# Cross-attention main loop: value matmuls regrouped by context tile, with new semaphore counts for staging, accumulator copy and probability slots

A Trainium2 kernel in raw Bass, reviewed for correctness before it was run.

## The reference

~~~python
import numpy as np
import jax
import jax.numpy as jnp
def _softmax(x, axis=-1):
    return jax.nn.softmax(x, axis=axis)
def _gelu(x):
    return jax.nn.gelu(x, approximate=True)
def _silu(x):
    return jax.nn.silu(x)
def _sigmoid(x):
    return jax.nn.sigmoid(x)
def _layernorm(x, axis=-1, eps=1e-05):
    m = jnp.mean(x, axis=axis, keepdims=True)
    v = jnp.var(x, axis=axis, keepdims=True)
    return (x - m) / jnp.sqrt(v + eps)
def _scatter_add(tgt, idx, src, axis=0):
    return tgt.at[idx].add(src)
def _segment_sum(src, seg, n):
    return jax.ops.segment_sum(src, seg, n)
kernel_name = 'mk_decoder_postln_d1_seqx_r8_d9b96c'
def setup_inputs(seed: int=0):
    np.random.seed(seed)
    _w = jnp.asarray
    def _rec_inputs():
        import jax
        import jax.numpy as jnp
        _rk = jax.random.key(seed)
        x = 0.0003765 + 1 * jax.random.normal(jax.random.fold_in(_rk, 1), (1, 1024, 128), jnp.float32)
        _lenS = 1024 - jax.random.randint(jax.random.fold_in(_rk, 7), (1,), 0, max(1, 1024 // 4) + 1, jnp.int32)
        _lenS2 = 6404 - jax.random.randint(jax.random.fold_in(_rk, 8), (1,), 0, max(1, 6404 // 4) + 1, jnp.int32)
        _ctx_1024P = jax.random.normal(jax.random.fold_in(_rk, 11), (1, 16, 128), jnp.float32)
        _ctx_1024c = jax.random.dirichlet(jax.random.fold_in(_rk, 511), 0.3 * jnp.ones((16,), jnp.float32), (1, 6404))
        _ctx_1024t = jnp.einsum('bsk,bkd->bsd', _ctx_1024c, _ctx_1024P)
        _ctx_1024t = _ctx_1024t * jax.lax.rsqrt(jnp.mean(jnp.square(_ctx_1024t)) + 1e-12) * 0.953939
        ctx_1024 = -0.000292821 + 1.00034 * (_ctx_1024t + 0.3 * jax.random.normal(jax.random.fold_in(_rk, 611), (1, 6404, 128), jnp.float32))
        return (x, ctx_1024)
    x, ctx_1024 = _rec_inputs()
    def _L0_attn_setup():
        import jax, jax.numpy as jnp
        import numpy as np
        B, T, D, R = (4, 256, 128, 32)
        key = jax.random.key(seed)
        kx, ku = jax.random.split(key)
        x = jax.random.normal(kx, (B, T, D), dtype=jnp.float32)
        U = jax.random.normal(ku, (D, R), dtype=jnp.float32) * 0.05
        return {'x': x, 'U': U}
    _L0_attn_all = _L0_attn_setup()
    _L0_attn_in = {k: v for k, v in _L0_attn_all.items() if k in ('U',)}
    del _L0_attn_all
    def _L0_xattn_setup():
        import jax, jax.numpy as jnp
        import numpy as np
        B, S, D, H = (2, 256, 128, 16)
        DEPTH = D // H
        def _split_heads(x):
            b, s, _ = x.shape
            return x.reshape(b, s, H, DEPTH).transpose(0, 2, 1, 3)
        key = jax.random.key(seed)
        ks = jax.random.split(key, 11)
        scale = 1.0 / np.sqrt(D)
        inp = {'v': jax.random.normal(ks[0], (B, S, D), jnp.float32), 'k': jax.random.normal(ks[1], (B, S, D), jnp.float32), 'q': jax.random.normal(ks[2], (B, S, D), jnp.float32), 'Wq': jax.random.normal(ks[3], (D, D), jnp.float32) * scale, 'bq': jnp.zeros((D,), jnp.float32), 'Wk': jax.random.normal(ks[4], (D, D), jnp.float32) * scale, 'bk': jnp.zeros((D,), jnp.float32), 'Wv': jax.random.normal(ks[5], (D, D), jnp.float32) * scale, 'bv': jnp.zeros((D,), jnp.float32), 'Wo': jax.random.normal(ks[6], (D, D), jnp.float32) * scale, 'bo': jnp.zeros((D,), jnp.float32)}
        return inp
    _L0_xattn_all = _L0_xattn_setup()
    _L0_xattn_in = {k: v for k, v in _L0_xattn_all.items() if k in ('Wq', 'bq', 'Wk', 'bk', 'Wv', 'bv', 'Wo', 'bo')}
    del _L0_xattn_all
    def _L0_ffn_setup():
        import jax, jax.numpy as jnp
        import numpy as np
        QMAX = 127.0
        def _ste_round(v):
            return v + jax.lax.stop_gradient(jnp.round(v) - v)
        def _act_fake_quant(x, clip_factor):
            scale = jax.nn.sigmoid(clip_factor) * jnp.max(jnp.abs(x)) / QMAX
            return jnp.clip(_ste_round(x / scale), -QMAX - 1.0, QMAX) * scale
        def _weight_fake_quant(w):
            scale = jnp.max(jnp.abs(w), axis=1, keepdims=True) / QMAX
            return jnp.clip(_ste_round(w / scale), -QMAX - 1.0, QMAX) * scale
        key = jax.random.key(seed)
        k1, k2, k3, k4 = jax.random.split(key, 4)
        B, S, H, I = (8, 1024, 128, 352)
        return {'x': jax.random.normal(k1, (B, S, H), dtype=jnp.float32), 'clip_x': jnp.full((1,), 4.0, dtype=jnp.float32), 'clip_down': jnp.full((1,), 4.0, dtype=jnp.float32), 'w_gate': jax.random.normal(k2, (I, H), dtype=jnp.float32) * 0.02, 'w_up': jax.random.normal(k3, (I, H), dtype=jnp.float32) * 0.02, 'w_down': jax.random.normal(k4, (H, I), dtype=jnp.float32) * 0.02}
    _L0_ffn_all = _L0_ffn_setup()
    _L0_ffn_in = {k: v for k, v in _L0_ffn_all.items() if k in ('clip_x', 'clip_down', 'w_gate', 'w_up', 'w_down')}
    del _L0_ffn_all
    return {'x': x, 'ctx_1024': ctx_1024, 'L0_attn_U': _L0_attn_in['U'], 'L0_xattn_Wq': _L0_xattn_in['Wq'], 'L0_xattn_bq': _L0_xattn_in['bq'], 'L0_xattn_Wk': _L0_xattn_in['Wk'], 'L0_xattn_bk': _L0_xattn_in['bk'], 'L0_xattn_Wv': _L0_xattn_in['Wv'], 'L0_xattn_bv': _L0_xattn_in['bv'], 'L0_xattn_Wo': _L0_xattn_in['Wo'], 'L0_xattn_bo': _L0_xattn_in['bo'], 'L0_ffn_clip_x': _L0_ffn_in['clip_x'], 'L0_ffn_clip_down': _L0_ffn_in['clip_down'], 'L0_ffn_w_gate': _L0_ffn_in['w_gate'], 'L0_ffn_w_up': _L0_ffn_in['w_up'], 'L0_ffn_w_down': _L0_ffn_in['w_down']}
def reference(x, ctx_1024, L0_attn_U, L0_xattn_Wq, L0_xattn_bq, L0_xattn_Wk, L0_xattn_bk, L0_xattn_Wv, L0_xattn_bv, L0_xattn_Wo, L0_xattn_bo, L0_ffn_clip_x, L0_ffn_clip_down, L0_ffn_w_gate, L0_ffn_w_up, L0_ffn_w_down):
    import jax
    import jax.numpy as jnp
    def _L0_attn_ref(x, U):
        import jax, jax.numpy as jnp
        import numpy as np
        B, T, D, R = (4, 256, 128, 32)
        y = jnp.einsum('btd,dr->btr', x, U)
        n = jnp.sum(y * y, axis=-1)
        cross = jnp.einsum('btr,bjr->btj', y, y)
        dist_sq = n[:, :, None] + n[:, None, :] - 2.0 * cross
        attn = jax.nn.softmax(-dist_sq, axis=-1)
        return jnp.einsum('btj,bjd->btd', attn, x)
    def _L0_xattn_ref(v, k, q, Wq, bq, Wk, bk, Wv, bv, Wo, bo):
        import jax, jax.numpy as jnp
        import numpy as np
        B, S, D, H = (2, 256, 128, 16)
        DEPTH = D // H
        def _split_heads(x):
            b, s, _ = x.shape
            return x.reshape(b, s, H, DEPTH).transpose(0, 2, 1, 3)
        qh = _split_heads(q @ Wq + bq)
        kh = _split_heads(k @ Wk + bk)
        vh = _split_heads(v @ Wv + bv)
        logits = jnp.einsum('bhsd,bhtd->bhst', qh, kh) / jnp.sqrt(jnp.asarray(DEPTH, qh.dtype))
        attn = jax.nn.softmax(logits, axis=-1)
        out = jnp.einsum('bhst,bhtd->bhsd', attn, vh)
        out = out.transpose(0, 2, 1, 3).reshape(out.shape[0], -1, D)
        return out @ Wo + bo
    def _L0_ffn_ref(x, clip_x, clip_down, w_gate, w_up, w_down):
        import jax, jax.numpy as jnp
        import numpy as np
        QMAX = 127.0
        def _ste_round(v):
            return v + jax.lax.stop_gradient(jnp.round(v) - v)
        def _act_fake_quant(x, clip_factor):
            scale = jax.nn.sigmoid(clip_factor) * jnp.max(jnp.abs(x)) / QMAX
            return jnp.clip(_ste_round(x / scale), -QMAX - 1.0, QMAX) * scale
        def _weight_fake_quant(w):
            scale = jnp.max(jnp.abs(w), axis=1, keepdims=True) / QMAX
            return jnp.clip(_ste_round(w / scale), -QMAX - 1.0, QMAX) * scale
        xq = _act_fake_quant(x, clip_x[0])
        gate = jnp.einsum('bsh,ih->bsi', xq, _weight_fake_quant(w_gate))
        up = jnp.einsum('bsh,ih->bsi', xq, _weight_fake_quant(w_up))
        h = _act_fake_quant(jax.nn.silu(gate) * up, clip_down[0])
        return jnp.einsum('bsi,hi->bsh', h, _weight_fake_quant(w_down))
    x = _layernorm(x + _L0_attn_ref(x, L0_attn_U), axis=-1)
    x = _layernorm(x + _L0_xattn_ref(ctx_1024, ctx_1024, x, L0_xattn_Wq, L0_xattn_bq, L0_xattn_Wk, L0_xattn_bk, L0_xattn_Wv, L0_xattn_bv, L0_xattn_Wo, L0_xattn_bo), axis=-1)
    x = _layernorm(x + _L0_ffn_ref(x, L0_ffn_clip_x, L0_ffn_clip_down, L0_ffn_w_gate, L0_ffn_w_up, L0_ffn_w_down), axis=-1)
    return x
_drawn_inputs = setup_inputs
def setup_inputs(seed=0):
    import zlib
    import numpy as np
    out = dict(_drawn_inputs(seed))
    spreads = {'L0_xattn_bq': (0.0, 0.361),
     'L0_xattn_bk': (0.0, 0.8),
     'L0_xattn_bv': (0.0, 0.1),
     'L0_xattn_bo': (0.0, 0.1)}
    factors = {'L0_attn_U': 8.0, 'L0_ffn_w_gate': 5.444, 'L0_ffn_w_up': 5.072, 'L0_ffn_w_down': 5.159}
    for name, (base, spread) in spreads.items():
        noise = np.random.default_rng([zlib.crc32(name.encode()), seed]).standard_normal(out[name].shape)
        drawn = base * np.exp(spread * noise) if base else spread * noise
        out[name] = jnp.asarray(drawn.astype(out[name].dtype))
    for name, factor in factors.items():
        out[name] = (out[name] * factor).astype(out[name].dtype)
    return out
~~~

## The kernel before

This version passed the check below.

Parts that the change does not touch are left out, as marked.

~~~python
from contextlib import ExitStack
import concourse.bass as bass
from concourse import mybir
F32 = mybir.dt.float32
BF16 = mybir.dt.bfloat16
I32 = mybir.dt.int32
ALU = mybir.AluOpType
ACT = mybir.ActivationFunctionType
AX = mybir.AxisListType
P = 128
D = 128
R = 32
T = 1024
TQ = T // P
HQ = 512
S = 6404
NT = -(-S // P)
LAST = S - (NT - 1) * P
CT = 3
NC = NT // CT
CK = CT * P
H = 16
DH = D // H
G = 4
NG = H // G
KR = 96
BU = 3
BPC = CT * G // BU
NP = 4
AHEAD = 3
PHASES = NG * (T // HQ)
LAST_UNITS = (CT - 1) * G + 1
LAST_BPC = LAST_UNITS // BU
BPP = (NC - 1) * BPC + LAST_BPC
HALF = NG * BPP
BLOCKS = PHASES * BPP
I = 352
IT = -(-I // P)
ISPANS = [(P, 0, 2), (I - 2 * P, 2, 3)]
EPS = 1e-5
QMAX = 127.0
ROUND = 1.5 * 2.0 ** 23
SCORE_LIMIT = 60.0
SCALE = float(DH) ** -0.5
assert NT == NC * CT and BPC == NP and NC % 4 == 1 and LAST <= P // G
assert LAST_UNITS % BU == 0 and HALF % NP == 0 and BLOCKS % (2 * NP) == 0
def decoder_layer(nc, x, ctx_in, U, Wq, bq, Wk, bk, Wv, bv, Wo, bo, clip_x, clip_down,
                  w_gate, w_up, w_down, out, score_limit=SCORE_LIMIT):
    stack = ExitStack()
    with stack:
        def sb(name, shape, dt=F32):
            return stack.enter_context(nc.sbuf_tensor(name, shape, dt))
        def sem(name):
            return stack.enter_context(nc.semaphore(name))
        k_parts_dram = nc.dram_tensor("k_parts_dram", [NC, 3, P, CK], BF16, kind="Internal")
        q_parts_dram = nc.dram_tensor("q_parts_dram", [2, 3, P, HQ], BF16, kind="Internal")
        shift_dram = nc.dram_tensor("shift_dram", [2, NG, 3, G, HQ], BF16, kind="Internal")
        ps = stack.enter_context(nc.psum_tensor("ps", [P, 8, 512], F32))
        ACC = [6, 7]
# ... lines 60 to 95 left out
        x2 = sb("x2", [P, TQ, D])
        ctx_nat = sb("ctx_nat", [P, 4, CT, D])
        ctx_t = sb("ctx_t", [P, 2, CK])
        kf = sb("kf", [P, 2, CK])
# ... lines 100 to 186 left out
        block = stack.enter_context(nc.Block())
        def load_k(sp, slot, chunk, group, signal, counter, count):
            src = k_parts_dram[chunk, 0, group, :].rearrange("(d k) t -> d (k t)", k=G)
            offsets = [sp.snap(src.offset + a * (P * CK)) for a in range(3)]
            sp.wait_ge(counter, count)
            for a in range(3):
                sp.dma_start(k_op[32 * a:32 * a + 24, slot, :, :].rearrange("p k t -> p (k t)"),
                             bass.AP(src.tensor, offsets[a], [[0, 3]] + [list(v) for v in src.ap])
                             ).then_inc(signal, 16)
        def load_q(sp, slot, half, group_rows, group, signal, counter=None, count=None):
            src = q_parts_dram[half, 0, group_rows, :].rearrange("(d k) t -> d (k t)", k=G)
            src = bass.AP(src.tensor, sp.snap(src.offset), [[P * HQ, 3]] + [list(v) for v in src.ap])
            if counter is not None:
                sp.wait_ge(counter, count)
            for a in range(3):
                sp.dma_start(q_op[32 * a:32 * a + 24, slot, :, :].rearrange("p k t -> p (k t)"),
                             src).then_inc(signal, 16)
            sp.dma_start(q_op[24:27, slot, :, :].rearrange("p k t -> p (k t)"),
                         shift_dram[half, group].rearrange("j k t -> j (k t)")).then_inc(signal, 16)
        def general_shift_sp(sp):
            with sp.Fori(0, 2) as half:
# ... lines 208 to 262 left out
        def _(sp):
            sp.dma_start(x_nat[:], x_rows).then_inc(x_loaded, 16)
            def load_ctx(c0, k):
                sp.dma_start(ctx_nat[:, k % 4], ctx_rows[:, bass.ds((c0 + k) * CT, CT), :]
                             ).then_inc(ctx_loaded[k % 4], 16)
            def store_k(c0, k):
# ... lines 269 to 283 left out
            sp.dma_start(w_dn[:], w_down).then_inc(ffn_w_loaded, 16)
            for j, clip in enumerate((clip_x, clip_down)):
                sp.dma_start(clips[:, j:j + 1], row_bc(clip)).then_inc(ffn_w_loaded, 16)
            sp.dma_start(wo_sb[:], Wo).then_inc(wo_loaded, 16)
# ... lines 288 to 295 left out
            sp.wait_ge(ctx_turned, last - 3)
            sp.dma_start(ctx_nat[:, 0, 0:CT - 1], ctx_rows[:, last * CT:last * CT + CT - 1, :]
                         ).then_inc(ctx_loaded[0], 16)
            tail = ctx_flat[S - P // G:S, :]
            sp.dma_start(ctx_nat[:, 0, CT - 1],
                         bass.AP(tail.tensor, tail.offset, [[0, G]] + [list(v) for v in tail.ap])
                         ).then_inc(ctx_loaded[0], 16)
# ... lines 303 to 313 left out
            for a in range(3):
                src = k_parts_dram[0, a, 0:32, :].rearrange("(d k) t -> d (k t)", k=G)
                sp.dma_start(k_op[32 * a:32 * a + 24, 0, :, :].rearrange("p k t -> p (k t)"),
                             bass.AP(src.tensor, src.offset, [[0, 3]] + [list(v) for v in src.ap])
                             ).then_inc(k_loaded[0], 16)
            for c in range(NC - 5, NC - 2):
                store_k(c - c % 4, c % 4)
# ... lines 321 to 323 left out
            for c in range(NC - 2, NC):
                store_k(c - c % 4, c % 4)
            for slot in range(4):
                sp.wait_ge(k_parts_written[slot], 16 * len(range(slot, NC, 4)))
            sp.wait_ge(flag_ready, 1)
            with sp.If(sp.value_load(flag[0:1, 0:1]) > 0):
                general_shift_sp(sp)
                sp.wait_ge(shift_written, 48 * 2 * NG)
                load_q(sp, 0, 0, slice(0, 32), 0, g_q_loaded, g_turned, 2 * NG + 1)
            with sp.Fori(0, 2) as half:
                for ph in range(NG):
                    f0 = half * HALF + ph * BPP
                    even = ph % 2
                    def load(slot, before, chunk, group):
                        load_k(sp, slot, chunk, slice(32 * group, 32 * group + 32), k_loaded[slot],
                               scores_done, before + (AHEAD + 2))
                    with sp.Fori(0, NC // 2) as r:
                        load(1 - even, f0 + r * (2 * BPC), r * 2 + 1, ph)
                        load(even, f0 + r * (2 * BPC) + BPC, r * 2 + 2, ph)
                    if ph < NG - 1:
                        load_q(sp, 1 - even, half, slice(32 * ph + 32, 32 * ph + 64), ph + 1,
                               q_loaded[1 - even])
                    else:
                        with sp.If(half < 1):
                            load_q(sp, 1 - even, 1, slice(0, 32), 0, q_loaded[1 - even])
                    load(1 - even, f0 + (NC - 1) * BPC, 0, (ph + 1) % NG)
            sp.wait_ge(k_loaded[0], 48 * (4 * NC + 1))
            sp.wait_ge(dve_tail, TAIL_OUT)
            sp.dma_start(out_rows, res[:]).then_inc(out_written, 16)
            sp.wait_ge(out_written, 16)
        @block.gpsimd
        def _(pool):
            chain = Chain(pool, pool_step)
# ... lines 357 to 368 left out
            for w, turned in ((wk_sb, wk_turned), (wq_sb, wq_turned), (bias_rows, bias_turned)):
                pool.wait_ge(w_loaded, W_LOADS)
                pool.tensor_copy(turned[:].rearrange("p (g d k) -> p g d k", g=NG, k=G),
                                 w[:].rearrange("p (g k d) -> p g d k", g=NG, k=G)
                                 ).then_inc(w_turned, 1)
            def third_part(c0, k):
# ... lines 375 to 381 left out
                                          channel_multiplier=1))
            chain.step(pool.affine_select(out=last_rows[:], in_=last_rows[:], compare_op=ALU.is_ge,
                                          fill=0.0, base=P // G - 1, pattern=[[P // G, G]],
                                          channel_multiplier=-1))
            pool.memset(zeros_bf[:], 0.0)
            pool.memset(v_all[:, :, :, DH:DH + 1], 1.0)
            chain.step(pool.memset(k_op[:], 1.0))
            pool.memset(q_op[:], 0.0).then_inc(consts_ready, 1)
            pool.tensor_copy(ident_bf[:], ident[:])
            pool.memset(ones_row[:], 1.0)
            pool.memset(ones_sq[:], 1.0)
            pool.memset(v_op[:, 1], 1.0)
            pool.memset(probs[:, 2:4], 1.0).then_inc(probs_ready, 2)
            for k in range(4):
                third_part(4, k)
            with pool.Fori(2, NC // 4) as r:
                for k in range(4):
                    third_part(r * 4, k)
            third_part(NC - 1, 0)
            pool.wait_ge(wo_loaded, 32)
            pool.wait_ge(dve_setup, V_X1)
            pool.tensor_tensor(
                x1_bo[:], x1[:],
                bass.AP(bo_bc[:].tensor, bo_bc[:].offset, [list(bo_bc[:].ap[0]), [0, TQ], [1, D]]),
                ALU.add).then_inc(x1_bo_ready, 1)
        @block.scalar
        def _(act):
            chain = Chain(act, act_step)
# ... lines 410 to 417 left out
            act.activation(y_sq[:], y_rhs[0:R, :], ACT.Square).then_inc(act_setup, 1)
            def turn_ctx(c0, k, first):
                act.wait_ge(ctx_turned, c0 + (k + 1))
                if not (first and k < 2):
                    act.wait_ge(v_projected, c0 + (k - 1))
                act.activation(ctx_t[:, k % 2, :], ps[:, k % 2, 0:CK], ACT.Copy).then_inc(ctx_t_ready, 1)
            def whole(c0, k, first):
                act.wait_ge(k_projected, c0 + (k + 1))
                if not (first and k < 2):
                    act.wait_ge(k_r_ready, c0 + (k - 1))
                act.activation(kf[:, k % 2, :], ps[:, 2 + k % 2, 0:CK], ACT.Identity,
                               bias=bias_cols[:, 0:1]).then_inc(kf_ready, 1)
            def first_part(c0, k, first):
                if not first:
                    act.wait_ge(k_parts_written[k % 4], c0 * 4 + 16 * (k // 4))
                act.wait_ge(kf_ready, c0 + (k + 1))
                act.activation(k_parts[:, k % 4, 0, :], kf[:, k % 2, :], ACT.Copy
                               ).then_inc(k_hi_ready, 1)
            def second_part(c0, k):
                act.wait_ge(k_r_ready, c0 + (k + 1))
                act.activation(k_parts[:, k % 4, 1, :], kr[:, k % 4, :], ACT.Copy
                               ).then_inc(k_mid_ready, 1)
            def prepare(c0, k, first, fresh):
                if not fresh or k >= 1:
                    if first and k == 1:
                        act.wait_ge(dve_setup, V_BIAS)
                    whole(c0, k - 1, first)
                turn_ctx(c0, k, first)
                if not fresh or k >= 1:
                    first_part(c0, k - 1, first)
                if not fresh or k >= 3:
                    second_part(c0, k - 3)
# ... lines 450 to 465 left out
            act.activation(o_t[:], ps[:, 4:6, :], ACT.Copy).then_inc(act_setup, 1)
            prepare(4, 0, False, True)
            prepare(4, 1, False, True)
            act.wait_ge(dve_setup, V_VAR)
            act.activation(rstd[:], mean_var[:, :, 1], ACT.Sqrt, bias=eps_col[:]).then_inc(act_setup, 1)
            prepare(4, 2, False, True)
            act.wait_ge(pe_setup, SETUP_X1T)
            act.activation(x_t[:], ps[:, 6:8, :], ACT.Copy).then_inc(act_setup, 1)
            prepare(4, 3, False, True)
            for half in range(2):
                act.wait_ge(pe_setup, SETUP_Q + half)
# ... lines 477 to 479 left out
            with act.Fori(2, NC // 4) as r:
                for k in range(4):
                    prepare(r * 4, k, False, False)
            prepare(NC - 1, 0, False, False)
            whole(NC - 1, 0, False)
            second_part(NC - 1, -2)
            first_part(NC - 1, 0, False)
            second_part(NC - 1, -1)
            second_part(NC - 1, 0)
            act.preload_act_table(ACT.Exp)
            act.wait_ge(k_parts_ready, NC)
            with act.Fori(0, BLOCKS // (2 * NP)) as r:
                for s in range(2 * NP):
                    act.wait_ge(scores_done, r * (2 * NP) + (s + 3 + AHEAD))
                    act.activation(probs[:, s % NP], ps[:, 3 * (s % 2):3 * (s % 2) + 3, :], ACT.Exp,
                                   scale=SCALE).then_inc(probs_ready, 1)
            act.wait_ge(pe_tail, TAIL_ATT_T)
            act.activation(o_t[:], ps[:, 0:2, :], ACT.Copy).then_inc(act_tail, 1)
            act.wait_ge(dve_tail, TAIL_VAR2)
            act.activation(rstd[:], mean_var[:, :, 1], ACT.Sqrt, bias=eps_col[:]).then_inc(act_tail, 1)
            for rows, a, b in ISPANS:
                for i in range(a, b):
                    act.wait_ge(pe_tail, TAIL_GU + i)
                    act.wait_ge(dve_tail, TAIL_XQ)
                    bank = 4 * (i % 2)
                    act.activation(silu[0:rows, i, :], ps[0:rows, bank:bank + 2, :], ACT.Silu,
# ... lines 506 to 515 left out
        def normalise(dve, chain, target, source):
# ... lines 517 to 520 left out
            return last
        @block.vector
        def _(dve):
            chain = Chain(dve, dve_step)
# ... lines 525 to 533 left out
            dve.memset(att_rden[:], 1.0).then_inc(acc_free, 1)
            def split(c0, k, first):
                kk = k % 2
                dve.wait_ge(v_projected, c0 + (k + 1))
                dve.tensor_tensor(
                    v_all[:, bass.ds((c0 + k) * CT, CT), :, 0:DH],
                    ps[:, 4 + kk, 0:CK].rearrange("p (j h d) -> p j h d", j=CT, d=DH),
                    bass.AP(bv_bc[:].tensor, bv_bc[:].offset,
                            [list(bv_bc[:].ap[0]), [0, CT], [DH, H], [1, DH]]),
                    ALU.add).then_inc(v_ready, 1)
                dve.wait_ge(k_hi_ready, c0 + (k + 1))
                if not first:
                    dve.wait_ge(k_parts_ready, c0 + (k - 3))
                dve.tensor_reduce(k_abs[:, bass.ds(c0 + k, 1)], kf[:, kk, :], AX.X, ALU.max,
# ... lines 548 to 560 left out
            def ffn_weights():
# ... lines 562 to 567 left out
                for rows, a, b in ISPANS:
                    dve.tensor_scalar(w_gu_scale[0:rows, :, a:b], w_gu_max[0:rows, :, a:b], 1.0 / QMAX,
                                      None, ALU.mult)
                chain.step(dve.tensor_scalar(w_dn_s[:, 1:2], w_dn_s[:, 0:1], 1.0 / QMAX, None, ALU.mult))
                for rows, a, b in ISPANS:
                    dve.reciprocal(w_gu_inv[0:rows, :, a:b], w_gu_scale[0:rows, :, a:b])
# ... lines 574 to 577 left out
                for w, inv, _ in each:
                    last = dve.tensor_scalar(w, w, inv, QMAX, ALU.mult, ALU.min)
                chain.step(last)
                for w, _, _ in each:
                    last = dve.tensor_scalar(w, w, -QMAX - 1.0, ROUND, ALU.max, ALU.add)
                chain.step(last)
                for w, _, q in each:
                    last = dve.tensor_scalar(q, w, ROUND, None, ALU.subtract)
                dve.tensor_scalar(dn_diag[:], ident[:], w_dn_s[:, 1:2], None, ALU.mult)
                chain.step(last)
            ffn_weights()
# ... lines 589 to 600 left out
            last.then_inc(dve_setup, 1)
            split(4, 0, False)
            dve.wait_ge(act_setup, ACT_STD1)
            last = normalise(dve, chain, x1, res)
            last.then_inc(dve_setup, 1)
            split(4, 1, False)
            split(4, 2, False)
            for half in range(2):
                dve.wait_ge(act_setup, ACT_Q + half)
# ... lines 610 to 616 left out
            dve.wait_ge(act_setup, ACT_SIG)
            chain.step(dve.tensor_scalar(sig[:], sig[:], 1.0, None, ALU.add))
            chain.step(dve.reciprocal(sig[:], sig[:]))
            chain.step(dve.tensor_scalar(sig[:], sig[:], 1.0 / QMAX, None, ALU.mult))
            split(4, 3, False)
            with dve.Fori(2, NC // 4) as r:
                for k in range(4):
                    split(r * 4, k, False)
            split(NC - 1, 0, False)
            dve.wait_ge(k_r_ready, NC)
            dve.wait_ge(v_ready, NC)
            dve.tensor_reduce(kq_max[:, 0:1], k_abs[:], AX.X, ALU.max)
            chain.step(dve.tensor_reduce(kq_max[:, 1:2], q_abs[:], AX.X, ALU.max))
            dve.tensor_tensor(kq_max[:, 2:3], kq_max[:, 0:1], kq_max[:, 1:2], ALU.mult
                              ).then_inc(dve_setup, 1)
            dve.wait_ge(pe_setup, SETUP_BOUND)
            chain.step(dve.tensor_reduce(bound[:, 0:H],
                                         ps[0:1, 1, 0:D].rearrange("p (g d k) -> p g k d", d=DH, k=G),
                                         AX.X, ALU.add))
            chain.step(dve.tensor_reduce(bound[:, H:H + 1], bound[:, 0:H], AX.X, ALU.max))
            dve.tensor_scalar(flag[:], bound[:, H:H + 1], score_limit / SCALE, None, ALU.is_gt
                              ).then_inc(flag_ready, 1)
            dve.wait_ge(flag_ready, 1)
            with dve.If(dve.value_load(flag[0:1, 0:1]) > 0):
                general_shift_dve(dve)
            def stage(slot, before, tile, head):
                dve.wait_ge(values_done, before + (AHEAD + 2))
                dve.tensor_copy(
                    v_op[:, slot].rearrange("p j (h d) -> p j h d", h=G),
                    v_all[:, bass.ds(tile, CT), head:head + G, :]).then_inc(v_staged, 1)
            def copy_acc(parity, blk):
                dve.wait_ge(values_done, blk + (AHEAD + 2))
                dve.tensor_copy(acc_sb[:], ps[:, ACC[parity], :]).then_inc(acc_copied, 1)
            def divide_acc(slot, parity, count):
                dve.wait_ge(acc_turned, count)
                turned = ps[:, ACC[parity], :].rearrange("p (j k d) -> p j k d", j=4, k=G)
                dve.reciprocal(att_rden[:], turned[:, :, :, DH]).then_inc(acc_copied, 1)
                dve.wait_ge(acc_copied, 2 * count)
                rden = att_rden[:].rearrange("p j k -> p (j k)")
                dve.tensor_tensor(
                    att[:, :, bass.ds(slot, 1)].rearrange("p j o k d -> p j (o k) d"),
                    turned[:, :, :, 0:DH],
                    bass.AP(rden.tensor, rden.offset, [list(rden.ap[0]), [G, 4], [1, G], [0, DH]]),
                    ALU.mult).then_inc(acc_free, 1)
            dve.tensor_tensor(v_all[:, NT - 1].rearrange("p (g k) d -> p g k d", k=G),
                              v_all[:, NT - 1].rearrange("p (g k) d -> p g k d", k=G),
                              bass.AP(last_rows[:].tensor, last_rows[:].offset,
                                      [list(last_rows[:].ap[0]), [0, NG], [1, G], [0, DH + 1]]),
                              ALU.mult).then_inc(v_ready, 1)
            dve.wait_ge(v_ready, NC + 1)
            with dve.Fori(0, 2) as half:
                for ph in range(NG):
                    f0 = half * HALF + ph * BPP
                    even, head = ph % 2, ph * G
                    stage(even, f0 - LAST_BPC, 0, head)
                    copy_acc(1 - even, f0)
                    stage(1 - even, f0, CT, head)
                    divide_acc(half * NG + ph, 1 - even, half * NG + (ph + 1))
                    with dve.Fori(1, NC // 2) as r:
                        c = r * 2
                        stage(even, f0 + c * BPC - BPC, c * CT, head)
                        stage(1 - even, f0 + c * BPC, c * CT + CT, head)
                    stage(even, f0 + (NC - 2) * BPC, (NC - 1) * CT, head)
            copy_acc(1, BLOCKS)
            divide_acc(PHASES, 1, PHASES + 1)
            dve.wait_ge(x1_bo_ready, 1)
            for b in range(2):
                dve.wait_ge(pe_tail, TAIL_WO + b)
                last = dve.tensor_tensor(res[:, 4 * b:4 * b + 4, :].rearrange("p j d -> p (j d)"),
                                         ps[:, WO_BANKS[b], :],
                                         x1_bo[:, 4 * b:4 * b + 4, :].rearrange("p j d -> p (j d)"),
                                         ALU.add)
            chain.step(last)
            last = moments(dve, chain, res)
            last.then_inc(dve_tail, 1)
            dve.wait_ge(pe_tail, TAIL_DN_BC)
# ... lines 693 to 704 left out
            dve.wait_ge(dve_tail, TAIL_X2)
            def global_scale(column, signal):
                dve.wait_ge(pe_tail, signal)
                dve.tensor_reduce(gmax_row[:, column:column + 1], ps[0:1, 2, 0:P], AX.X, ALU.max
                                  ).then_inc(dve_tail, 1)
                dve.wait_ge(pe_tail, signal + 1)
                chain.step(dve.tensor_scalar(act_s[:, 2 * column:2 * column + 1], ps[:, 2, P:P + 1],
                                             sig[:, column:column + 1], None, ALU.mult))
                chain.step(dve.reciprocal(act_s[:, 2 * column + 1:2 * column + 2],
                                          act_s[:, 2 * column:2 * column + 1]))
# ... lines 715 to 717 left out
            dve.tensor_scalar(x2_t, ps[:, 0:2, :].rearrange("p b t -> p (b t)"), act_s[:, 1:2], QMAX,
                              ALU.mult, ALU.min)
            for rows, a, b in ISPANS:
                last = dve.tensor_scalar(gu_s[0:rows, :, a:b], w_gu_scale[0:rows, :, a:b],
                                         act_s[0:rows, 0:1], None, ALU.mult)
            chain.step(last)
            chain.step(dve.tensor_scalar(x2_t, x2_t, -QMAX - 1.0, ROUND, ALU.max, ALU.add))
            dve.tensor_scalar(xq_t[:], x2_t, ROUND, None, ALU.subtract).then_inc(dve_tail, 1)
            for rows, a, b in ISPANS:
                for i in range(a, b):
# ... lines 728 to 739 left out
            for rows, a, b in ISPANS:
                hv = h_f[0:rows, a:b, :].rearrange("p k t -> p (k t)")
                chain.step(dve.tensor_scalar(hv, hv, act_s[0:rows, 3:4], QMAX, ALU.mult, ALU.min))
                chain.step(dve.tensor_scalar(hv, hv, -QMAX - 1.0, ROUND, ALU.max, ALU.add))
                dve.tensor_scalar(hq[0:rows, a:b, :].rearrange("p k t -> p (k t)"), hv, ROUND, None,
                                  ALU.subtract).then_inc(dve_tail, 1)
            for b in range(2):
# ... lines 747 to 760 left out
        def _(pe):
# ... lines 762 to 773 left out
            pe.transpose(ps[:, 5, 0:2], bias_turned[:], ident[0:2, 0:2]).then_inc(pe_setup, 1)
            def turn(c0, k, first):
                pe.wait_ge(ctx_loaded[k % 4], c0 * 4 + 16)
                if not (first and k < 2):
# ... lines 778 to 780 left out
                last.then_inc(ctx_turned, 1)
            def project(c0, k, first):
                pe.wait_ge(ctx_t_ready, c0 + (k + 1))
                if not (first and k < 2):
                    pe.wait_ge(kf_ready, c0 + (k - 1))
                    pe.wait_ge(v_ready, c0 + (k - 1))
                pe.matmul(ps[:, 2 + k % 2, 0:CK], wk_turned[:], ctx_t[:, k % 2, :],
                          start=True, stop=True).then_inc(k_projected, 1)
                for j in range(CT):
                    last = pe.matmul(ps[:, 4 + k % 2, P * j:P * j + P],
                                     ctx_t[:, k % 2, P * j:P * j + P], wv_sb[:], start=True, stop=True)
                last.then_inc(v_projected, 1)
            def prepare(c0, k):
                turn(c0, k, False)
                project(c0, k - 1, False)
            turn(0, 0, True)
            turn(0, 1, True)
            project(0, 0, True)
            turn(0, 2, True)
            pe.wait_ge(act_setup, 1)
            pe.wait_ge(dve_setup, V_YL)
# ... lines 802 to 805 left out
            project(0, 1, True)
            turn(0, 3, True)
            pe.wait_ge(dve_setup, V_NROW)
            for j in range(TQ):
# ... lines 810 to 814 left out
            def attend(j):
                pe.wait_ge(attn_e_ready, j + 1)
                for b in range(2):
                    last = pe.matmul(ps[:, 4 + b, :], x_nat[:, j, :], attn_e[:, j, HQ * b:HQ * b + HQ],
                                     start=(j == 0), stop=(j == TQ - 1), skip_group_check=True)
                if j == TQ - 1:
                    last.then_inc(attn_o_done, 1)
# ... lines 822 to 839 left out
            last.then_inc(pe_setup, 1)
            turn(4, 0, False)
            prepare(4, 1)
            prepare(4, 2)
            pe.wait_ge(dve_setup, V_X1)
            for j in range(TQ):
                last = pe.transpose(ps[:, 6 + j // 4, P * (j % 4):P * (j % 4) + P], x1[:, j, :], ident[:])
            last.then_inc(pe_setup, 1)
            prepare(4, 3)
            pe.wait_ge(act_setup, ACT_X1T)
            for half in range(2):
                pe.matmul(ps[:, 6 + half, :], wq_turned[:], x_t[:, HQ * half:HQ * half + HQ],
                          start=True, stop=True).then_inc(pe_setup, 1)
            with pe.Fori(2, NC // 4) as r:
                for k in range(4):
                    prepare(r * 4, k)
            pe.wait_ge(act_setup, ACT_Q + 1)
            pe.wait_ge(consts_ready, 1)
            for parity, (signal, ahead) in enumerate(((values_done, AHEAD), (scores_done, AHEAD + 2))):
                pe.matmul(ps[:, ACC[parity], :], zeros_bf[:, 0:P], zeros_bf[:], start=True, stop=True,
                          skip_group_check=True).then_inc(signal, ahead)
            pe.wait_ge(ctx_loaded[0], 16 * (NC // 4) + 32)
            pe.wait_ge(ctx_t_ready, NC - 2)
            for j in range(CT):
                last = pe.transpose(ps[:, 0, P * j:P * j + P], ctx_nat[:, 0, j, :], ident[:])
            last.then_inc(ctx_turned, 1)
            project(NC - 1, -1, False)
            project(NC - 1, 0, False)
            pe.wait_ge(dve_setup, V_KQ)
            pe.transpose(ps[0:1, 1, 0:P], kq_max[:, 2:3], ident[:]).then_inc(pe_setup, 1)
            pe.wait_ge(flag_ready, 1)
            with pe.If(pe.value_load(flag[0:1, 0:1]) > 0):
                general_shift_pe(pe)
                pe.wait_ge(g_q_loaded, 64 * (2 * NG + 1))
            pe.wait_ge(v_ready, NC)
            pe.wait_ge(kf_ready, NC)
            def scores(slot, q, ph, last_chunk, s):
                for u in range(BU):
                    bank = BU * ((ph + s) % 2) + u
                    j, k = divmod(s * BU + u, G)
                    if last_chunk and j == CT - 1:
                        for k in range(G):
                            a = P // G * k
                            last = pe.matmul(ps[a:a + P // G, bank, :],
                                             k_op[0:KR, slot, k, P * j + a:P * j + a + P // G],
                                             q_op[0:KR, q, k, :], start=True, stop=True,
                                             skip_group_check=True)
                    else:
                        last = pe.matmul(ps[:, bank, :], k_op[0:KR, slot, k, P * j:P * j + P],
                                         q_op[0:KR, q, k, :], start=True, stop=True)
                last.then_inc(scores_done, 1)
            def values(slot, parity, block, last_chunk, s, first_chunk=False):
                for u in range(BU):
                    j, k = divmod(s * BU + u, G)
                    for k in range(G) if last_chunk and j == CT - 1 else (k,):
                        last = pe.matmul(ps[32 * k:32 * k + DH + 1, ACC[parity], :],
                                         v_op[:, slot, j, (DH + 1) * k:(DH + 1) * (k + 1)],
                                         probs[:, block % NP, u, :], start=first_chunk and j == 0,
                                         stop=True, skip_group_check=True)
                last.then_inc(values_done, 1)
            def chunk(ph, odd, f, v_count, next_k, new_phase=False, last_chunk=False, phase_count=None):
                slot, q = (ph + odd) % 2, ph % 2
                blocks = LAST_BPC if last_chunk else BPC
                for s in range(blocks):
                    pe.wait_ge(probs_ready, f + (s + 1))
                    scores(slot, q, ph, last_chunk, s)
                    if s == 2:
                        pe.wait_ge(v_staged, v_count)
                        if new_phase:
                            pe.wait_ge(acc_free, phase_count)
                    if s == blocks - 1:
                        pe.wait_ge(k_loaded[1 - slot], next_k)
                    block = ph * BPP + s - 2
                    if s >= 2:
                        values(slot, q, block, last_chunk, s - 2, new_phase)
                    elif new_phase:
                        values(1 - slot, 1 - q, block, True, LAST_BPC + s - 2)
                    else:
                        values(1 - slot, q, block, False, BPC + s - 2)
                if new_phase:
                    turn_acc(1 - q, phase_count)
            def turn_acc(parity, count):
                pe.wait_ge(acc_copied, 2 * count - 1)
                for j in range(4):
                    last = pe.transpose(ps[:, ACC[parity], P * j:P * j + P], acc_sb[:, P * j:P * j + P],
                                        ident[:])
                last.then_inc(acc_turned, 1)
            pe.wait_ge(k_loaded[0], 48)
            with pe.Fori(0, 2) as half:
                for ph in range(NG):
                    f0 = half * HALF + ph * BPP
                    def loads(m):
                        return half * (2 * 48 * NC) + (m // 2 + 1) * 48
                    m0 = ph * NC
                    v0 = half * (NG * NC) + m0
                    pe.wait_ge(q_loaded[ph % 2], half * 128 + (64 * (ph // 2) + 64))
                    chunk(ph, 0, f0, v0 + 1, loads(m0 + 1), new_phase=True,
                          phase_count=half * NG + (ph + 1))
                    with pe.Fori(0, NC // 4 - 1) as i:
                        for c in range(1, 5):
                            chunk(ph, c % 2, f0 + i * (4 * BPC) + c * BPC, v0 + i * 4 + (c + 1),
                                  i * 96 + loads(m0 + c + 1))
                    for c in range(NC - 4, NC):
                        chunk(ph, c % 2, f0 + c * BPC, v0 + (c + 1), loads(m0 + c + 1),
                              last_chunk=c == NC - 1)
            for s in range(2):
                pe.wait_ge(probs_ready, BLOCKS + 1 + s)
                values((PHASES * NC - 1) % 2, 1, BLOCKS + s - 2, True, LAST_BPC + s - 2)
            turn_acc(1, PHASES + 1)
            pe.wait_ge(acc_free, PHASES + 2)
            for j in range(TQ):
                half, st = divmod(j, 4)
                last = pe.transpose(ps[:, half, P * st:P * st + P],
                                    att[:, st, 1 + 4 * half:5 + 4 * half].rearrange("p g k d -> p (g k d)"),
                                    ident[:])
            last.then_inc(pe_tail, 1)
            pe.wait_ge(act_tail, 1)
            for j in range(TQ):
                last = pe.matmul(ps[:, WO_BANKS[j // 4], P * (j % 4):P * (j % 4) + P],
                                 o_t[:, P * j:P * j + P], wo_sb[:], start=True, stop=True)
# ... lines 960 to 975 left out
            for j in range(TQ):
                pe.transpose(ps[:, j // 4, P * (j % 4):P * (j % 4) + P], x2[:, j, :], ident[:])
            def spread_max(column, at, first):
                pe.wait_ge(dve_tail, at)
                pe.transpose(ps[0:1, 2, 0:P], gmax[:, column:column + 1], ident[:]).then_inc(pe_tail, 1)
                pe.wait_ge(dve_tail, at + 1)
                pe.matmul(ps[:, 2, P:P + 1], ones_row[:], gmax_row[:, first:first + 1], start=True,
                          stop=True).then_inc(pe_tail, 1)
            spread_max(0, TAIL_GM2, 0)
# ... lines 985 to 1005 left out
W_LOADS = 16 * 6
FFN_LOADS = 16 * 7
SETUP_XT, SETUP_YT, SETUP_BIAS, SETUP_NROW, SETUP_NCOL, SETUP_OT, SETUP_X1T = 1, 2, 3, 4, 5, 6, 7
SETUP_Q = 8
SETUP_BOUND = 10
# ... lines 1011 to 1013 left out
WO_BANKS = [6, 2]
TAIL_VAR2, TAIL_X2, TAIL_GM2, TAIL_XQ = 1, 7, 8, 10
TAIL_GU_FREE = 10
TAIL_GM3, TAIL_HQ, TAIL_VAR3, TAIL_OUT = 14, 17, 18, 19
ACT_STD2, ACT_SILU, ACT_STD3 = 2, 3, 6
_INS = ['x', 'ctx_1024', 'L0_attn_U', 'L0_xattn_Wq', 'L0_xattn_bq', 'L0_xattn_Wk', 'L0_xattn_bk',
        'L0_xattn_Wv', 'L0_xattn_bv', 'L0_xattn_Wo', 'L0_xattn_bo', 'L0_ffn_clip_x',
        'L0_ffn_clip_down', 'L0_ffn_w_gate', 'L0_ffn_w_up', 'L0_ffn_w_down']
def kernel(**inputs):
# ... lines 1023 to 1028 left out
    for name in _INS:
        a = _np.ascontiguousarray(inputs[name])
        arrays[f"in_{name}_dram"] = a
        args.append(nc.dram_tensor(f"in_{name}_dram", a.shape, _mybir.dt.from_np(a.dtype),
                                   kind="ExternalInput").ap())
    args.append(nc.dram_tensor("out_0_dram", (1, T, D), F32, kind="ExternalOutput").ap())
# ... lines 1035 to 1038 left out
~~~

## The change

The value matmuls of the attention loop are issued one 128-row context tile at a time, all four heads together, instead of in the three-unit blocks that the scores use. Each head then writes its own 32-partition quadrant of the accumulator bank in turn. `values_done` now counts three tiles per chunk, so staging and the accumulator copy are paced by chunk number. The accumulator transpose moves into chunk 1, and the wait for the next K chunk moves one block earlier to hide latency.

~~~diff
--- before.py
+++ after.py
@@ -26,9 +26,9 @@
 KR = 96
 BU = 3
 BPC = CT * G // BU
 NP = 4
-AHEAD = 3
+AHEAD = 5
 PHASES = NG * (T // HQ)
 LAST_UNITS = (CT - 1) * G + 1
 LAST_BPC = LAST_UNITS // BU
 BPP = (NC - 1) * BPC + LAST_BPC
@@ -335,9 +335,9 @@
                     f0 = half * HALF + ph * BPP
                     even = ph % 2
                     def load(slot, before, chunk, group):
                         load_k(sp, slot, chunk, slice(32 * group, 32 * group + 32), k_loaded[slot],
-                               scores_done, before + (AHEAD + 2))
+                               scores_done, before + AHEAD)
                     with sp.Fori(0, NC // 2) as r:
                         load(1 - even, f0 + r * (2 * BPC), r * 2 + 1, ph)
                         load(even, f0 + r * (2 * BPC) + BPC, r * 2 + 2, ph)
                     if ph < NG - 1:
@@ -390,9 +390,9 @@
             pool.tensor_copy(ident_bf[:], ident[:])
             pool.memset(ones_row[:], 1.0)
             pool.memset(ones_sq[:], 1.0)
             pool.memset(v_op[:, 1], 1.0)
-            pool.memset(probs[:, 2:4], 1.0).then_inc(probs_ready, 2)
+            pool.memset(probs[:, 1:4], 1.0).then_inc(probs_ready, 2)
             for k in range(4):
                 third_part(4, k)
             with pool.Fori(2, NC // 4) as r:
                 for k in range(4):
@@ -489,9 +489,9 @@
             act.preload_act_table(ACT.Exp)
             act.wait_ge(k_parts_ready, NC)
             with act.Fori(0, BLOCKS // (2 * NP)) as r:
                 for s in range(2 * NP):
-                    act.wait_ge(scores_done, r * (2 * NP) + (s + 3 + AHEAD))
+                    act.wait_ge(scores_done, r * (2 * NP) + (s + 1 + AHEAD))
                     act.activation(probs[:, s % NP], ps[:, 3 * (s % 2):3 * (s % 2) + 3, :], ACT.Exp,
                                    scale=SCALE).then_inc(probs_ready, 1)
             act.wait_ge(pe_tail, TAIL_ATT_T)
             act.activation(o_t[:], ps[:, 0:2, :], ACT.Copy).then_inc(act_tail, 1)
@@ -638,15 +638,15 @@
                               ).then_inc(flag_ready, 1)
             dve.wait_ge(flag_ready, 1)
             with dve.If(dve.value_load(flag[0:1, 0:1]) > 0):
                 general_shift_dve(dve)
-            def stage(slot, before, tile, head):
-                dve.wait_ge(values_done, before + (AHEAD + 2))
+            def stage(slot, m, tile, head):
+                dve.wait_ge(values_done, m * CT + 1)
                 dve.tensor_copy(
                     v_op[:, slot].rearrange("p j (h d) -> p j h d", h=G),
                     v_all[:, bass.ds(tile, CT), head:head + G, :]).then_inc(v_staged, 1)
-            def copy_acc(parity, blk):
-                dve.wait_ge(values_done, blk + (AHEAD + 2))
+            def copy_acc(parity, m):
+                dve.wait_ge(values_done, m * CT + 1)
                 dve.tensor_copy(acc_sb[:], ps[:, ACC[parity], :]).then_inc(acc_copied, 1)
             def divide_acc(slot, parity, count):
                 dve.wait_ge(acc_turned, count)
                 turned = ps[:, ACC[parity], :].rearrange("p (j k d) -> p j k d", j=4, k=G)
@@ -665,20 +665,19 @@
                               ALU.mult).then_inc(v_ready, 1)
             dve.wait_ge(v_ready, NC + 1)
             with dve.Fori(0, 2) as half:
                 for ph in range(NG):
-                    f0 = half * HALF + ph * BPP
+                    m = half * (NG * NC) + ph * NC
                     even, head = ph % 2, ph * G
-                    stage(even, f0 - LAST_BPC, 0, head)
-                    copy_acc(1 - even, f0)
-                    stage(1 - even, f0, CT, head)
+                    stage(even, m, 0, head)
+                    copy_acc(1 - even, m)
+                    stage(1 - even, m + 1, CT, head)
                     divide_acc(half * NG + ph, 1 - even, half * NG + (ph + 1))
                     with dve.Fori(1, NC // 2) as r:
-                        c = r * 2
-                        stage(even, f0 + c * BPC - BPC, c * CT, head)
-                        stage(1 - even, f0 + c * BPC, c * CT + CT, head)
-                    stage(even, f0 + (NC - 2) * BPC, (NC - 1) * CT, head)
-            copy_acc(1, BLOCKS)
+                        stage(even, m + r * 2, r * (2 * CT), head)
+                        stage(1 - even, m + r * 2 + 1, r * (2 * CT) + CT, head)
+                    stage(even, m + (NC - 1), (NC - 1) * CT, head)
+            copy_acc(1, PHASES * NC)
             divide_acc(PHASES, 1, PHASES + 1)
             dve.wait_ge(x1_bo_ready, 1)
             for b in range(2):
                 dve.wait_ge(pe_tail, TAIL_WO + b)
@@ -854,9 +853,9 @@
                 for k in range(4):
                     prepare(r * 4, k)
             pe.wait_ge(act_setup, ACT_Q + 1)
             pe.wait_ge(consts_ready, 1)
-            for parity, (signal, ahead) in enumerate(((values_done, AHEAD), (scores_done, AHEAD + 2))):
+            for parity, (signal, ahead) in enumerate(((values_done, 1), (scores_done, AHEAD))):
                 pe.matmul(ps[:, ACC[parity], :], zeros_bf[:, 0:P], zeros_bf[:], start=True, stop=True,
                           skip_group_check=True).then_inc(signal, ahead)
             pe.wait_ge(ctx_loaded[0], 16 * (NC // 4) + 32)
             pe.wait_ge(ctx_t_ready, NC - 2)
@@ -887,38 +886,35 @@
                     else:
                         last = pe.matmul(ps[:, bank, :], k_op[0:KR, slot, k, P * j:P * j + P],
                                          q_op[0:KR, q, k, :], start=True, stop=True)
                 last.then_inc(scores_done, 1)
-            def values(slot, parity, block, last_chunk, s, first_chunk=False):
-                for u in range(BU):
-                    j, k = divmod(s * BU + u, G)
-                    for k in range(G) if last_chunk and j == CT - 1 else (k,):
-                        last = pe.matmul(ps[32 * k:32 * k + DH + 1, ACC[parity], :],
-                                         v_op[:, slot, j, (DH + 1) * k:(DH + 1) * (k + 1)],
-                                         probs[:, block % NP, u, :], start=first_chunk and j == 0,
-                                         stop=True, skip_group_check=True)
+            def values(slot, ph, j, last_chunk, first=False):
+                for k in range(G):
+                    block, u = divmod(j * G + (0 if last_chunk and j == CT - 1 else k), BU)
+                    last = pe.matmul(ps[32 * k:32 * k + DH + 1, ACC[ph % 2], :],
+                                     v_op[:, slot, j, (DH + 1) * k:(DH + 1) * (k + 1)],
+                                     probs[:, (ph * BPP + block) % NP, u, :], start=first, stop=True,
+                                     skip_group_check=True)
                 last.then_inc(values_done, 1)
-            def chunk(ph, odd, f, v_count, next_k, new_phase=False, last_chunk=False, phase_count=None):
+            def chunk(ph, odd, f, v_count, next_k, new_phase=False, last_chunk=False, phase_count=None,
+                      turn=False):
                 slot, q = (ph + odd) % 2, ph % 2
-                blocks = LAST_BPC if last_chunk else BPC
-                for s in range(blocks):
+                for s in range(LAST_BPC if last_chunk else BPC):
                     pe.wait_ge(probs_ready, f + (s + 1))
                     scores(slot, q, ph, last_chunk, s)
                     if s == 2:
+                        pe.wait_ge(k_loaded[1 - slot], next_k)
+                    if s == 3:
                         pe.wait_ge(v_staged, v_count)
                         if new_phase:
                             pe.wait_ge(acc_free, phase_count)
-                    if s == blocks - 1:
-                        pe.wait_ge(k_loaded[1 - slot], next_k)
-                    block = ph * BPP + s - 2
-                    if s >= 2:
-                        values(slot, q, block, last_chunk, s - 2, new_phase)
+                        values(slot, ph, 0, False, first=new_phase)
                     elif new_phase:
-                        values(1 - slot, 1 - q, block, True, LAST_BPC + s - 2)
-                    else:
-                        values(1 - slot, q, block, False, BPC + s - 2)
-                if new_phase:
-                    turn_acc(1 - q, phase_count)
+                        values(1 - slot, (ph - 1) % NG, s, True)
+                    elif s < 2:
+                        values(1 - slot, ph, s + 1, False)
+                    elif turn:
+                        turn_acc(1 - q, phase_count)
             def turn_acc(parity, count):
                 pe.wait_ge(acc_copied, 2 * count - 1)
                 for j in range(4):
                     last = pe.transpose(ps[:, ACC[parity], P * j:P * j + P], acc_sb[:, P * j:P * j + P],
@@ -934,18 +930,20 @@
                     v0 = half * (NG * NC) + m0
                     pe.wait_ge(q_loaded[ph % 2], half * 128 + (64 * (ph // 2) + 64))
                     chunk(ph, 0, f0, v0 + 1, loads(m0 + 1), new_phase=True,
                           phase_count=half * NG + (ph + 1))
+                    chunk(ph, 1, f0 + BPC, v0 + 2, loads(m0 + 2), turn=True,
+                          phase_count=half * NG + (ph + 1))
                     with pe.Fori(0, NC // 4 - 1) as i:
-                        for c in range(1, 5):
+                        for c in range(2, 6):
                             chunk(ph, c % 2, f0 + i * (4 * BPC) + c * BPC, v0 + i * 4 + (c + 1),
                                   i * 96 + loads(m0 + c + 1))
-                    for c in range(NC - 4, NC):
+                    for c in range(NC - 3, NC):
                         chunk(ph, c % 2, f0 + c * BPC, v0 + (c + 1), loads(m0 + c + 1),
                               last_chunk=c == NC - 1)
-            for s in range(2):
-                pe.wait_ge(probs_ready, BLOCKS + 1 + s)
-                values((PHASES * NC - 1) % 2, 1, BLOCKS + s - 2, True, LAST_BPC + s - 2)
+            for j in range(CT):
+                pe.wait_ge(probs_ready, BLOCKS + min(j + 1, 2))
+                values((PHASES * NC - 1) % 2, NG - 1, j, True)
             turn_acc(1, PHASES + 1)
             pe.wait_ge(acc_free, PHASES + 2)
             for j in range(TQ):
                 half, st = divmod(j, 4)
~~~

## The check

The check is the build for the chip, then a run in the instruction-level simulator with its race detector on. The run must end, and the outputs must be finite and agree with the reference within bounds. The ways it can end:

A. it passes
B. a data race: two accesses to the same memory (SBUF, PSUM or DRAM) that nothing orders, a PSUM bank conflict among them
C. a semaphore race: a wait that different increments can meet, or an increment or clear that is not ordered with a wait and can change what the wait sees
D. deadlock or hang: instructions wait on each other for ever, whether the build finds the cycle, the simulator stops, or the run times out
E. NaN or inf turns up in an output or on the way
F. wrong values: finite, but they differ from the reference by more than the check allows
G. a read of memory that was never written or still holds another tile's data, or an access out of bounds
H. the build refuses the kernel: no space, an operand or instruction that the hardware rules do not allow, or a check of the builder such as low-precision accumulation
I. the chip stops the program with an error

## The review, before the run

Constants: NC=17, BPC=4, LAST_BPC=3, BPP=67, BLOCKS=536, PHASES=8. Let m be the global chunk number; the prologue's dummy chunk is m=-1.

**Scores and exp.** `scores_done` starts at AHEAD=5. ACT waits for f+1+5 on block f, which is the count after `scores(f)`. SP's `before + AHEAD` equals the old `before + 5`. PE waits `probs_ready >= f+1` with 2 preloaded, so exp f-2 is done before its score banks are reused. Safe.

**Probs slots.**
- Tile 0 reads blocks 0 and 1 after the wait at s=3, when exps f and f+1 are done.
- Tile 1 reads blocks 1 and 2 at the next chunk's s=0, and tile 2 reads blocks 2 and 3 at s=1. Both are ready by then.
- Each slot's last reader is issued before the scores that release its overwrite. For example, block 2 is last read before `scores(f+6)`.
- At a phase change, tiles 0, 1 and 2 of the short chunk run at s=0, 1 and 2, with the same result.
- The slot index (ph·67+block)%4 is right, because a chunk adds 4 and a half adds 268.
- The dummy tiles read slots 1, 2 and 3, which `probs[:, 1:4]` now fills.

**K loads.** The wait at s==2 needs only chunk n-1's scores, so it makes no cycle. The trips 0, 1, 2–13 and 14–16 cover 17 chunks, and `loads` and `v_count` match them.

**Accumulator flags.** Each head has its own quadrant, and `start=first` opens each quadrant once per phase. `acc_free` is waited on before those writes. Safe.

**values_done.** It starts at 1 and gets three increments per chunk, dummy included. After chunk m it stands at 1+3(m+2).
- `stage(slot, m, ...)` waits for 3m+1, which means chunk m-2 is finished. That is the last reader of the same `v_op` slot, so it is correct.
- `stage(1 - even, m + 1, ...)` waits for 3m+4, which means chunk m-1 is finished. Also correct.

**copy_acc is the least trusted place.** It reads `ps[:, ACC[parity], :]`, the previous phase's accumulator, whose last chunk is m-1. That needs 3m+4.
- The code calls `copy_acc(1 - even, m)` and waits `m * CT + 1`, which is 3m+1. That count is reached when chunk m-2 is done.
- PE issues the last chunk's three tiles later, at s=0, 1 and 2 of the new phase: `values(1 - slot, (ph - 1) % NG, s, True)`. They write the same bank.
- The old wait, `blk + (AHEAD + 2)` with `blk = f0`, covered every block of the old phase.

With numbers, at phase 1 m=17 and the copy waits for 52. Chunk 16 raises the count through 53, 54 and 55. At the end, `copy_acc(1, PHASES * NC)` waits for 409 while the final count is 412. At phase 0 the copy of bank 7 waits only for the preloaded 1, while the dummy tiles still have to write bank 7.

Nothing else orders the two. The `stage(even, m, ...)` ahead of the copy on DVE waits for the same 3m+1. In the other direction, PE's tiles at s=0..2 wait on `probs_ready`; the `k_loaded` wait there involves only SP. The first PE wait on the copy itself is `acc_copied` in `turn_acc`, in chunk 1. The `v_staged` wait at s=3 comes after those writes and counts a stage that precedes the copy.

So a DVE read and PE writes of one PSUM bank and quadrant are unordered. The Trainium skill's page "PSUM — Partial Sum Buffer" lists a TensorE write against a VectorE read of one bank and quadrant as a collision. If timing kept them apart, the copy would drop 260 of 6404 keys per phase. The race detector should report the missing order first.

**Deadlock.** The chain stage m, copy, stage m+1, turn in chunk 1, divide, stage m+2 makes progress. `acc_copied` and `acc_turned` counts agree.

Chances: A 4, B 84, C 2, D 2, E 1, F 5, G 1, H 1, I 0.

Forecast: B

## The result

The version failed with a data race.

~~~text
PsumBankConflict: PSUM bank conflict (core 0): DVE READ(ps) and the earlier PE WRITE(ps) both use PSUM bank 7, partitions 0-31, and nothing orders them: the earlier instruction is PE instruction #204 and engine DVE is only synchronized with PE instructions through #193. Two engines may not access one 2048-byte PSUM bank within the same 32-partition quadrant at the same time, reads included and whether or not their bytes overlap (here partitions 0-8 on PE and 0-127 on DVE): the bank is one single-ported RAM per partition and the hardware does not arbitrate. On trn2 the NEFF runs to completion and NRT reports TRAINIUM_NC_ERROR_TYPE_PSUM_COLLISION (NRT_EXEC_COMPLETED_WITH_ERR, code 1004), a colliding read can return corrupted data and a colliding Activation or DVE write is mostly dropped; measured for every pairing of a PE write, an Activation read or write and a DVE read or write in one block, clean across quadrants and across banks. Order the two with a semaphore wait, or put them on different banks. (neuron-cc's scheduler fences such pairs, in a pass concourse does not run; Tile serializes the accesses to each PSUM bank.)
Prior Instruction I-2214 :  PE Matmult out=[dt.float32@ps_set+3584:[[4096, 9], [1, 512]]] in=[dt.float32@probs_set+3584:[[6144, 128], [1, 512]], dt.float32@v_op_set+144:[[216, 128], [1, 9]]] start_tensor_calc=False stop_tensor_calc=True tile_size=(128, 32) tile_position=(0, 0) 
Current Instruction I-1364 : DVE TensorCopy wait:S[values_done]>=R[DVE_tmp_1359] out=[dt.float32@acc_sb_set:[[512, 128], [1, 512]]] in=[dt.float32@ps_set+3584:[[4096, 128], [1, 512]]]  update:S[acc_copied]++1
~~~

## The repair

A later version passed the same check. Against the failing version:

~~~diff
--- before.py
+++ after.py
@@ -639,19 +639,19 @@
             dve.wait_ge(flag_ready, 1)
             with dve.If(dve.value_load(flag[0:1, 0:1]) > 0):
                 general_shift_dve(dve)
             def stage(slot, m, tile, head):
                 dve.wait_ge(values_done, m * CT + 1)
                 dve.tensor_copy(
                     v_op[:, slot].rearrange("p j (h d) -> p j h d", h=G),
                     v_all[:, bass.ds(tile, CT), head:head + G, :]).then_inc(v_staged, 1)
             def copy_acc(parity, m):
-                dve.wait_ge(values_done, m * CT + 1)
+                dve.wait_ge(values_done, m * CT + (CT + 1))
                 dve.tensor_copy(acc_sb[:], ps[:, ACC[parity], :]).then_inc(acc_copied, 1)
             def divide_acc(slot, parity, count):
                 dve.wait_ge(acc_turned, count)
                 turned = ps[:, ACC[parity], :].rearrange("p (j k d) -> p j k d", j=4, k=G)
                 dve.reciprocal(att_rden[:], turned[:, :, :, DH]).then_inc(acc_copied, 1)
                 dve.wait_ge(acc_copied, 2 * count)
                 rden = att_rden[:].rearrange("p j k -> p (j k)")
                 dve.tensor_tensor(
                     att[:, :, bass.ds(slot, 1)].rearrange("p j o k d -> p j (o k) d"),
@@ -897,18 +897,20 @@
                 last.then_inc(values_done, 1)
             def chunk(ph, odd, f, v_count, next_k, new_phase=False, last_chunk=False, phase_count=None,
                       turn=False):
                 slot, q = (ph + odd) % 2, ph % 2
                 for s in range(LAST_BPC if last_chunk else BPC):
                     pe.wait_ge(probs_ready, f + (s + 1))
                     scores(slot, q, ph, last_chunk, s)
                     if s == 2:
                         pe.wait_ge(k_loaded[1 - slot], next_k)
+                        if last_chunk:
+                            pe.wait_ge(v_staged, v_count)
                     if s == 3:
                         pe.wait_ge(v_staged, v_count)
                         if new_phase:
                             pe.wait_ge(acc_free, phase_count)
                         values(slot, ph, 0, False, first=new_phase)
                     elif new_phase:
                         values(1 - slot, (ph - 1) % NG, s, True)
                     elif s < 2:
                         values(1 - slot, ph, s + 1, False)
~~~

## Which parts matter

Each of these was run through the same check:

- only the part of the repair at lines 648 to 648 (from `dve.wait_ge(values_done, m * CT + 1)`) of the failing version: failed with a data race ("RaceCondition: Single-core race (core 0) / READ(v_op) without proper synchronization with prior op WRITE(v_op) which is DVE instruction #162, but this READ is only synchronized with DVE instructions through #161. / Prior Instruction I-1439 : DVE TensorCopy wait:S[values_done]>=R[DVE_tmp_1436] out=[dt.float32@v_op_set:[[216, 128], [1, 108]]] in=[dt.float32@v_all_set+6912:[[7344, 128], [144, 3], [1, 36]]]  update:S[v_staged]++1")
- only the part of the repair at lines 906 to 906 (from `if s == 3:`) of the failing version: failed with a data race, as before

## Why

Two waits are wrong after the regrouping. The printed message is about the first.

**The copy wait.** `copy_acc(1 - even, m)` reads the previous phase's accumulator bank, whose last writer is chunk m-1. `values_done` starts at 1 and gains `CT` = 3 per chunk, the dummy chunk included. It stands at 3m+1 when chunk m-2 is finished and at 3m+4 when chunk m-1 is. The new code waits for `m * CT + 1`. That is the right value for `stage`, whose slot was last read by chunk m-2, but it is one chunk too early for the copy.

The last chunk's tiles are issued in the next phase at s = 0, 1, 2 by `values(1 - slot, (ph - 1) % NG, s, True)`, into the bank being copied. PE does not wait for the copy until `turn_acc` in chunk 1.

The message decodes to exactly this.
- `ps_set+3584` is bank 7.
- `v_op_set+144` is slot 1, j=1, k=0, since a slot holds 108 elements and a tile 36.
- `probs_set+3584` is slot 2, u=1, and (ph·67+1)%4 = 2 gives ph=3. The last-chunk call made at ph=0, s=1 passes these operands. Calls made in odd chunks inside phase 3 pass them too, so the instruction numbers below are needed to tell them apart.

The copy's wait uses a register, so it is the copy inside the loop and not the final `copy_acc(1, PHASES * NC)`.

The numbers 193 and 204 fit the first half. DVE last synchronised with the transpose that raises `SETUP_BOUND`. If only array instructions are counted, three scores, four values, three scores and one value follow, which makes 11. In that trip m=0, so the wait is for 1, which the zeroing matmul has already supplied. PE's s=0 and s=1 are released by the preloaded `probs_ready`.

**The staging wait.** `pe.wait_ge(v_staged, v_count)` moved from s==2 to s==3, but the loop is `range(LAST_BPC if last_chunk else BPC)` and `LAST_BPC` is 3. The last chunk never reaches s==3, so it never waits for its own `v_op` copy. PE's previous `v_staged` wait is chunk 15's. The last chunk's tiles read `v_op` at s = 0, 1, 2 of the next phase, or after the loop for the final phase.

The run with only line 648 repaired shows this. The unordered writer is a `v_op` copy from `v_all_set+6912`. With 144 elements per tile that is tile 48, which is (NC-1)·CT, and head 0. So it is the last stage of ph=0. Its number, 162, is one past 161; that fits chunk 15's stage being the last one PE had waited for.

**The repair.**
- `m * CT + (CT + 1)` makes the copy wait for chunk m-1. The final copy then waits for 412, the full total of 1 + 3·137.
- The added `if last_chunk:` wait at s == 2 puts the last stage before every later read of it, the tiles after the loop included.

Neither closes a cycle. The third tile of chunk m-1 is issued at s=2 before PE waits at s=3. The last stage needs only chunk m+14, which is finished before chunk 16 reaches s=2.

Both parts are needed, because each alone still failed with a data race. They add real ordering and do not merely quiet the checker. The rest of the change, such as the probability slots, the head order and the `AHEAD` arithmetic, stayed as it was in the version that passed.

Not settled: the run with only the line 906 part is reported as failing as before, without its message.

## On a chip

It can fail there too, depending on timing. The skill's PSUM page says a TensorE write and a VectorE read on one bank and quadrant at the same time raise `PSUM_COLLISION` (status 1004) and the read can return wrong data; by the code, an early copy of a real phase's accumulator could also miss some or all of the last chunk's contribution. The `v_op` race could, by the code, let matmuls use an older chunk's values; no chip run is shown.

## The review in hindsight

The forecast and the cause of the reported conflict were right. The deciding step was to apply the count 1+3(m+2) separately to each user of the shared formula: 3m+1 suits `stage` but is one chunk short for `copy_acc`. The review also pointed at the very place reported, phase 0 and bank 7, with the wait met by the preloaded 1.

It missed the second race. Its line "The trips 0, 1, 2–13 and 14–16 cover 17 chunks, and `loads` and `v_count` match them" compared the values passed to the waits but not whether each wait is executed. It did not ask whether every chunk reaches `if s == 3:`. The header `for s in range(LAST_BPC if last_chunk else BPC)`, beside the review's own LAST_BPC=3, shows that the last chunk does not.

The `values_done` section then checked only that a stage does not overwrite a slot too early. It did not check that the last chunk's reads follow its stage. Repairing only the place the review named would have failed again.

## What to carry to other kernels

When a semaphore changes its unit, recompute each wait from the last writer or reader it must cover; two waits of the same form may need different counts, as the slot reuse and the accumulator copy did here. When a wait moves to another step of an inner loop, check that the shortest trip still reaches that step. For every buffer check both directions, written before read and read before overwritten, and keep looking after the first race is found.
